# A change to a kernel

A Trainium2 kernel in raw Bass. Each change is traced through the code before it is run; then its result is given, and at the end why.

## The inputs

From the reference program:

~~~python
kernel_name = 'mk_rec_standalone_d1_rec_r8_0dc4d7'
~~~

The reference program's inputs, by name, type and shape:

~~~text
r_x_idx: int32 [2048, 26]
L0_rec_embed_table: float32 [26, 12500, 16]
L0_rec_w1_table: float32 [26, 12500]
L0_rec_w1_bias: float32 [1]
L0_rec_mlp_w1: float32 [416, 400]
L0_rec_mlp_b1: float32 [400]
L0_rec_mlp_w2: float32 [400, 400]
L0_rec_mlp_b2: float32 [400]
L0_rec_mlp_w3: float32 [400, 1]
L0_rec_mlp_b3: float32 [1]
L0_rec_cin_w0: float32 [128, 26, 26]
L0_rec_cin_w1: float32 [128, 128, 26]
L0_rec_cin_w2: float32 [128, 128, 26]
L0_rec_lin_w: float32 [384, 1]
L0_rec_lin_b: float32 [1]
~~~

## The kernel

This version passes the check below. Parts that the changes do not touch are left out, as marked.

~~~python
from contextlib import ExitStack
import numpy as np
import concourse.bass as bass
from concourse import mybir
F32 = mybir.dt.float32
F32R = mybir.dt.float32r
F16 = mybir.dt.float16
I32 = mybir.dt.int32
ALU = mybir.AluOpType
ACT = mybir.ActivationFunctionType
AX = mybir.AxisListType
P = 128
BANK = 512
QUAD = BANK // P
GROUPS = (9, 9, 8)
LOOKS = 4
FIRST_LOOK = 2
LATER = 2
PIECES = 4
EARLY = 18
PER_UNIT = 2
COLS = 98
WIDE = 26
SHARES = 4
def look_tables():
    rows = np.arange(P)[:, None] + P * np.arange(SHARES)[None, :]
    return rows.astype(np.float32), np.broadcast_to(np.arange(WIDE, dtype=np.float32), (P, WIDE))
def pair_tables(f_all, step, low, lin_row):
    first = [sum(GROUPS[:g]) for g in range(3)]
# ... lines 30 to 70 left out
    flat = [np.eye(P, dtype=np.float32), to_sq, cross_sq, put, fm, *look_tables()]
    return pick.reshape(P, -1), np.concatenate([x.reshape(P, -1) for x in flat], axis=1)
def deepfm_cin_kernel(nc, x_idx, rows, w1_bias, mlp_w1, mlp_b1, mlp_w2, mlp_b2, mlp_w3, mlp_b3,
                      cin_w0, cin_w1, cin_w2, lin_w, lin_b, out):
    N, F = x_idx.shape
    R = rows.shape[1]
    D = R - 1
    V = rows.shape[0] // F
    K = cin_w0.shape[0]
    H = mlp_w1.shape[1]
    T = N // P
    HALF = F // 2
    N1, N2, N3 = GROUPS
    F2, F3 = N1, N1 + N2
    NW = sum(n * (n + 1) // 2 for n in GROUPS)
    ROW1 = NW
    NROW = NW + 1
    ORD = [N1 * N1, N2 * N2, N3 * N3]
    X12, X13, X23 = N1 * N2, N1 * N3, N2 * N3
    NX_ = X12 + X13 + X23
    WO = [0, ORD[0], ORD[0] + ORD[1]]
    XO = sum(ORD)
    LINO = XO + NX_
    NCOL = LINO + F
    NC = 3
    LIN = 96
    CK = [P, P, LIN + F]
    NQ = 4
    NU = NQ * NC
    NX = 2
    NPROD = NX + NU
    RING = 3
    C8 = D // 2
    STEP = 32
    LO = 2 * STEP
    HR = H - 3 * P
    REST = LO + HR + 1
    HALF_P = P // 2
    LAST = V - COLS * (P - 1)
    YCOL = BANK - T
    assert COLS * P >= V > COLS * (P - 1) and WIDE * SHARES >= COLS and WIDE * R <= YCOL and K * F <= 2 * COLS * R
    assert K == P and F < STEP and 2 * LO == P and STEP * 3 + F <= NROW < P and NX_ - P - 1 == LIN and D == 16 and N % P == 0 and F == sum(GROUPS) and X12 <= P
    with ExitStack() as ctx:
        def sb(name, shape, dt=F32):
            return ctx.enter_context(nc.sbuf_tensor(name, shape, dt))
        def psum(name):
            return ctx.enter_context(nc.psum_tensor(name, [P, BANK], F32))
        def sem(name):
            return ctx.enter_context(nc.semaphore(name))
        BLOCKS = (("y12", 0, 0, WO[1], True, N2, N1, N2),
# ... lines 121 to 132 left out
        EMB = 3
# ... lines 134 to 161 left out
        LW = COLS * R
# ... lines 163 to 177 left out
        KEY_TILES = T - FIRST_LOOK - 1
# ... lines 179 to 203 left out
        zt_hi = sb("zt_hi", [P, 3 * STEP + P], F32R)
        zt_lo = sb("zt_lo", [P, 3 * STEP + P], F32R)
        m1_hi = sb("m1_hi", [P, C8, H], F32R)
        m1_lo = sb("m1_lo", [P, C8 // 2, H], F32R)
        x_two = sb("x_two", [P, 4, P], F32R)
        m2_raw = sb("m2_raw", [P, 4, H])
        m2_hi = sb("m2_hi", [P, 3, H], F32R)
        m2_lo = sb("m2_lo", [P, 3, H], F32R)
        m2_rest = sb("m2_rest", [REST, H], F32R)
        w3_all = sb("w3_all", [P, H])
        h1 = sb("h1", [P, 3 * P + REST])
        h1t_hi = sb("h1t_hi", [P, 3, P], F32R)
        h1t_lo = sb("h1t_lo", [P, 3, P], F32R)
        h1t_rest = sb("h1t_rest", [REST, P], F32R)
        h2w3 = by_row[:].rearrange("p n w -> p (n w)")[:, 0:H]
        first_all = sb("first_all", [P, F])
        mlp_out = sb("mlp_out", [P, T])
        first = sb("first", [P, T])
        partial = sb("partial", [P, T])
        bias3 = sb("bias3", [P, 3])
        bias = sb("bias", [P, 1])
        y = sb("y", [P, T])
        ones = sb("ones", [P, 1])
        y_dram = [nc.dram_tensor(f"y{n}_scratch", (BLOCKS[n][5] * GROUPS[BLOCKS[n][1]] * BLOCKS[n][6] * BLOCKS[n][7],),
                                 F32).ap() for n in range(len(BLOCKS))]
        yl_dram = nc.dram_tensor("yl_scratch", (F, 2 * NX_), F32).ap()
        key_dram = nc.dram_tensor("key_scratch", (T * LOOKS, P), F16).ap()
        ps_s = [psum(f"ps_s{c}") for c in range(RING)]
        ps_t = psum("ps_t")
        ps_q = [psum("ps_q0"), psum("ps_q1")]
        ps_mlp = psum("ps_mlp")
        ps_y = psum("ps_y")
        idx0_in, idx_in, ix_step, ix_ready = sem("idx0_in"), sem("idx_in"), sem("ix_step"), sem("ix_ready")
        base_ready, tables_in, pick_in = sem("base_ready"), sem("tables_in"), sem("pick_in")
        m2_zeroed = sem("m2_zeroed")
        m1_zeroed, const_ready, moved_zeroed = sem("m1_zeroed"), sem("const_ready"), sem("moved_zeroed")
        w2_in, w1_in, w0_in = [sem(f"w2_in{h}") for h in range(2)], [sem(f"w1_in{h}") for h in range(2)], sem("w0_in")
        lin_in, m1_in, m2_in, small_in = sem("lin_in"), sem("m1_in"), sem("m2_in"), sem("small_in")
        m_done, m_copied, b_done, b_copied = sem("m_done"), sem("m_copied"), sem("b_done"), sem("b_copied")
        ap_ready, bp_ready = sem("ap_ready"), sem("bp_ready")
        t_copied = sem("t_copied")
        y_blocks, yl_block, s_blocks = sem("y_blocks"), sem("yl_block"), sem("s_blocks")
        y_copied, y_stored = sem("y_copied"), [sem(f"y_stored{n}") for n in range(7)]
        moved_in, t_in = [sem(f"moved_in{g}") for g in range(3)], sem("t_in")
        t_step, total_ready = sem("t_step"), sem("total_ready")
        by_row_done, by_row_copied = sem("by_row_done"), sem("by_row_copied")
        za_done, zlin_done = sem("za_done"), sem("zlin_done")
        zw_hi_ready, zw_lo_ready = sem("zw_hi_ready"), sem("zw_lo_ready")
        zt_hi_ready, zt_lo_ready = sem("zt_hi_ready"), sem("zt_lo_ready")
        m1_hi_ready, m2_hi_ready = sem("m1_hi_ready"), sem("m2_hi_ready")
        m1_lo_ready, m2_lo_ready, bias_ready = sem("m1_lo_ready"), sem("m2_lo_ready"), sem("bias_ready")
        look_zeroed, look_in, look_step = sem("look_zeroed"), [sem(f"look_in{i}") for i in range(LOOKS)], sem("look_step")
        look_hi_ready, look_lo_ready = sem("look_hi_ready"), sem("look_lo_ready")
        keys_out, keys_copied, keys_stored = sem("keys_out"), sem("keys_copied"), sem("keys_stored")
        keys_first_in, keys_in = sem("keys_first_in"), [sem(f"keys_in{b}") for b in range(2)]
        one_hot_ready, rows_out = sem("one_hot_ready"), sem("rows_out")
        look_masked, looked = sem("look_masked"), sem("looked")
        gathered = [sem(f"gathered{t}") for t in range(T)]
        gathered_late = sem("gathered_late")
        by_pos_ready = sem("by_pos_ready")
        filled = sem("filled")
        hi_ready = sem("hi_ready")
        lo_ready = sem("lo_ready")
        x32_ready = sem("x32_ready")
        quad_done, q_bank_free = sem("quad_done"), sem("q_bank_free")
        third_done, prod_ready, y_done = sem("third_done"), sem("prod_ready"), sem("y_done")
        tri_prod, tri_added, prod_added, folds = sem("tri_prod"), sem("tri_added"), sem("prod_added"), sem("folds")
        h1_zeroed = sem("h1_zeroed")
        h1_done, h1_ready, h1t_done = sem("h1_done"), sem("h1_ready"), sem("h1t_done")
        h1t_hi_ready, h1t_lo_ready = sem("h1t_hi_ready"), sem("h1t_lo_ready")
        h2_done, mlp_done, row_sums = sem("h2_done"), sem("mlp_done"), sem("row_sums")
        partial_ready, y_ready, out_stored = sem("partial_ready"), sem("y_ready"), sem("out_stored")
        def by_row_ps(n):
            return (ps_mlp, ps_y)[n // 4][:, n % 4 * P:(n % 4 + 1) * P]
        def x_no(t, h):
            return NPROD * t + h
        def s_no(t, u):
            return NPROD * t + NX + u
        def x_bank(t):
            return ps_s[(NU + 1) * t % RING]
        def s_bank(t, u):
            return ps_s[((NU + 1) * t + 1 + u) % RING]
        def looks(t):
            return LOOKS if FIRST_LOOK <= t < T else 0
        def look_no(t, i):
            return LOOKS * (t - FIRST_LOOK) + i
        def look_at(t, slot):
            n = LOOKS * t + slot - LATER
            return (FIRST_LOOK + n // LOOKS, n % LOOKS) if 0 <= n < look_no(T, 0) else None
        def looked_by(t):
            return min(max(LOOKS * t + 1 - LATER, 0), look_no(T, 0))
        LOOK_SPLIT = {3: 0, 5: 1, 7: 2, 9: 3}
        ROWS = {0: 0, 3: 1, 6: 2, 9: 3}
        KEYS = {3: 1, 6: 2, 8: 3}
        PICKED = {3: 0, 6: 1, 9: 2}
        CONSTS = 10
        WARM, WARM_FIRST, WARM_LAST = 8, 4, (4, 4)
        MOVES = [3 + 2, 2 + 2, 1 + 2]
        block = ctx.enter_context(nc.Block())
        def leave(eng, n):
            name, g, c0, col, ab, n_b, n_c, n_d = BLOCKS[n]
            n_a, here = GROUPS[g], {"y12": y12, "y13": y13, "y23": y23}[name]
            run = n_c * n_d
            order = [[run, n_a], [n_a * run, n_b]] if ab else [[run, n_b * n_a]]
            eng.dma_start(bass.AP(y_dram[n].tensor, y_dram[n].offset, order + [[1, run]]),
                          here[:, c0:c0 + run]).then_inc(y_stored[n], 16)
        def move(eng, n):
            name, g, c0, col, ab, n_b, n_c, n_d = BLOCKS[n]
            n_a = GROUPS[g]
            eng.wait_ge(y_stored[n], 16)
            eng.dma_start(moved[0:n_a * n_c, g, col:col + n_b * n_d].rearrange("p (b d) -> p b d", d=n_d),
                          bass.AP(y_dram[n].tensor, y_dram[n].offset,
                                  [[n_d, n_a * n_c], [n_a * n_c * n_d, n_b], [1, n_d]])).then_inc(moved_in[g], 16)
        def move_lin(eng, g, col, n, row, offset, st_a):
            n_a = GROUPS[g]
            eng.dma_start(moved[0:n_a * n_a, g, LINO + col:LINO + col + n],
                          bass.AP(yl_dram.tensor, yl_dram.offset + row * 2 * NX_ + offset,
                                  [[st_a, n_a], [2 * NX_, n_a], [1, n]])).then_inc(moved_in[g], 16)
        @block.sync
        def _(sp):
            by_tile = x_idx.rearrange("(p t) f -> p t f", t=T)
            sp.dma_start(idx_raw[:, 0:1, :], by_tile[:, 0:1, :]).then_inc(idx0_in, 16)
            sp.dma_start(idx_raw[:, 1:T, :], by_tile[:, 1:T, :]).then_inc(idx_in, 16)
            for h in range(2):
                ls = slice(HALF_P * h, HALF_P * (h + 1))
                sp.dma_start(w2[0:HALF_P, ls], cin_w2[0:HALF_P, ls]).then_inc(w2_in[h], 16)
            sp.wait_ge(w2_in[0], 16 * 2)
            for h in range(2):
                ls = slice(HALF_P * h, HALF_P * (h + 1))
                sp.dma_start(w1[0:HALF_P, ls], cin_w1[0:HALF_P, ls]).then_inc(w1_in[h], 16)
                if h == 0:
                    sp.wait_ge(m1_zeroed, 1)
                    by_step = mlp_w1.rearrange("(c e k) h -> e k c h", e=2, k=F)
                    for e in range(2):
                        sp.dma_start(m1_raw[STEP * e:STEP * e + F, :, :], by_step[e]).then_inc(m1_in, 16)
                    sp.dma_start(m1_raw[F:F + 1, C8 - 2, :], mlp_b1.rearrange("(o h) -> o h", o=1)).then_inc(m1_in, 16)
            sp.dma_start(w0, cin_w0).then_inc(w0_in, 16)
            sp.dma_start(tables[:], tables_dram).then_inc(tables_in, 16)
            sp.dma_start(pick[:].rearrange("p e c -> p (e c)").bitcast(F32), pick_dram).then_inc(pick_in, 16)
            sp.wait_ge(m2_zeroed, 1)
            sp.dma_start(m2_raw[:, 0:3, :], mlp_w2[0:3 * P, :].rearrange("(c k) h -> k c h", k=P)).then_inc(m2_in, 16)
            for r in (0, 32, LO):
                sp.dma_start(m2_raw[r:r + HR, 3, :], mlp_w2[3 * P:H, :]).then_inc(m2_in, 16)
            for r in (32, LO):
                sp.dma_start(m2_raw[r + HR:r + HR + 1, 3, :], mlp_b2.rearrange("(o h) -> o h", o=1)).then_inc(m2_in, 16)
            for n, copies in enumerate((1, 1, 1, 2, 2, 3)):
                sp.wait_ge(y_copied, copies)
                leave(sp, n)
            sp.wait_ge(moved_zeroed, 1)
            move(sp, 0)
            move(sp, 1)
            sp.wait_ge(y_stored[6], 16)
            move_lin(sp, 0, F2, N2, 0, 0, N2)
            move_lin(sp, 0, F3, N3, 0, X12, N3)
            move(sp, 2)
            move(sp, 4)
            W = 2 * NX_
            sp.dma_start(t_moved[:, 0, :], bass.AP(yl_dram.tensor, yl_dram.offset + F2 * W + X12,
                                                   [[N3, N1], [W, N2], [1, N3]])).then_inc(t_in, 16)
            sp.dma_start(t_moved[:, 1, :], bass.AP(yl_dram.tensor, yl_dram.offset + X12 + X13,
                                                   [[W, N1], [N3, N2], [1, N3]])).then_inc(t_in, 16)
            sp.wait_ge(keys_copied, 1)
            sp.dma_start(key_dram, key_t[:]).then_inc(keys_stored, 16)
            for g in range(3):
                sp.wait_ge(moved_in[g], 16 * MOVES[g])
            sp.wait_ge(keys_stored, 16)
            sp.dma_start(key_first[:].rearrange("p i n -> p (i n)"),
                         key_dram[LOOKS * FIRST_LOOK:LOOKS * (FIRST_LOOK + 1), :].rearrange(
                             "r n -> (r n)").partition_broadcast(P)).then_inc(keys_first_in, 16)
            sp.wait_ge(look_zeroed, 1)
            for i in range(LOOKS):
                if i == 2:
                    sp.wait_ge(look_zeroed, 2)
                    for n in range(3, 6):
                        sp.wait_ge(y_stored[n], 16)
                at = (F - LOOKS + i) * V
                for r, r_end in ((0, 112), (112, P - 1)):
                    sp.dma_start(look_raw[i][r:r_end, :], rows[at + r * COLS:at + r_end * COLS, :].rearrange(
                        "(p c) r -> p (c r)", c=COLS)).then_inc(look_in[i], 16)
                sp.dma_start(look_raw[i][P - 1:P, 0:LAST * R], rows[at + (P - 1) * COLS:at + V, :].rearrange(
                    "(p c) r -> p (c r)", c=LAST)).then_inc(look_in[i], 16)
# ... lines 385 to 394 left out
        def _(pool):
            pool.iota(row_base[:], pattern=[[V, F]], base=0, channel_multiplier=0).then_inc(base_ready, 1)
            SETUP_STEPS = {16: (m_done, 1), 22: (b_done, 1), 34: (s_blocks, 1), 41: (by_row_done, 1), 47: (za_done, 1)}
            for t in range(T):
# ... lines 399 to 403 left out
                for f in range(F - looks(t)):
                    if F * t + f in SETUP_STEPS:
                        signal, value = SETUP_STEPS[F * t + f]
                        pool.wait_ge(signal, value)
                    if t >= EMB - 1 and f and f % PER_UNIT == 0:
                        behind = s_no(t - EMB, NC + f // PER_UNIT - 1) if t >= EMB else s_no(0, f // PER_UNIT)
                        pool.wait_ge(hi_ready, behind + 1)
# ... lines 411 to 413 left out
        def within(mat, g, width):
            n, s = GROUPS[g], sum(GROUPS[:g])
            base = mat
            return bass.AP(base.tensor, base.offset + s * width + s, [list(base.ap)[0], [width, n], [1, n]])
        def across(mat, g, h, width, swapped=False):
            n, m = GROUPS[g], GROUPS[h]
            s, r = sum(GROUPS[:g]), sum(GROUPS[:h])
            off, st = (r * width + s, [[1, n], [width, m]]) if swapped else (s * width + r, [[width, n], [1, m]])
            return bass.AP(mat.tensor, mat.offset + off, [list(mat.ap)[0]] + st)
        ACROSS = ((0, 1, 0, X12), (0, 2, X12, X13), (1, 2, X12 + X13, X23))
        @block.scalar
        def _(act):
# ... lines 426 to 452 left out
            def sum_first(t):
                act.activation(first_all[:], emb[t % EMB][:, :, D], ACT.Copy,
                               accum_out=first[:, t:t + 1]).then_inc(row_sums, 1)
            def copy_last_early():
                act.wait_ge(gathered[T - 1], 16 * EARLY)
                act.wait_ge(looked, look_no(T - 1, LOOKS))
                for fs in (slice(0, EARLY), slice(F - LOOKS, F)):
                    act.activation(by_pos[:, :, fs], emb[(T - 1) % EMB][:, fs, 0:D].rearrange("p f d -> p d f"), ACT.Copy)
            def copy_last_late():
                fs = slice(EARLY, F - LOOKS)
                act.wait_ge(gathered_late, 16 * (F - LOOKS - EARLY))
                act.activation(by_pos[:, :, fs], emb[(T - 1) % EMB][:, fs, 0:D].rearrange("p f d -> p d f"),
                               ACT.Copy).then_inc(by_pos_ready, 2)
            def copy_by_position(t):
                act.wait_ge(gathered[t], 16 * (F - looks(t)))
                if looks(t):
                    act.wait_ge(looked, look_no(t, LOOKS))
                act.activation(by_pos[:, :, 0:F], emb[t % EMB][:, :, 0:D].rearrange("p f d -> p d f"),
                               ACT.Copy).then_inc(by_pos_ready, 2)
            def x_high(t, h):
                act.wait_ge(filled, x_no(t, NX))
                rs = slice(LO * h, LO * (h + 1))
                act.activation(xt[t % 2][rs, h], x_bank(t)[rs, :].rearrange("p (c n) -> p c n", c=4),
                               ACT.Copy).then_inc(hi_ready, 1)
            def x_full(t):
                act.wait_ge(lo_ready, x_no(t, NX))
                ps = x_bank(t)[:].rearrange("p (c n) -> p c n", c=4)
                act.activation(x32[t % 2][:], ps, ACT.Copy)
                act.activation(x_two[:], ps, ACT.Copy).then_inc(x32_ready, 1)
            def square(t, u):
                q, c = divmod(u, NC)
                ps, k = s_bank(t, u), (P, P, LIN)[c]
                act.wait_ge(filled, s_no(t, u) + 1)
                act.activation(z_hi[0:k, c, :], ps[0:k, :], ACT.Square)
                if c == 2:
                    act.activation(z_hi[LIN:LIN + F, c, :], ps[LIN:LIN + F, :], ACT.Copy)
                if c == 0 and not (t == T - 1 and u == 0):
                    if NQ * t + q >= 2:
                        act.wait_ge(prod_ready, NQ * t + q - 1)
                    act.activation(left[0:k, q % 2, :], ps[0:k, :], ACT.Square)
                act.activation(ps[0:k, :], ps[0:k, :], ACT.Square).then_inc(hi_ready, 1)
            def hidden1(t):
                act.wait_ge(h1_done, t + 1)
                if t == 0:
                    act.wait_ge(const_ready, CONSTS)
                act.activation(h1[:, 0:H], ps_mlp[:, 0:H], ACT.Relu)
                act.activation(h1[:, 3 * P + 32:3 * P + 96 - 32 + HR].rearrange("p (a b) -> p a b", b=HR)[:, 0:3:2, :],
                               ps_mlp[:, 3 * P:H].unsqueeze(1).to_broadcast([P, 2, HR]),
                               ACT.Relu).then_inc(h1_ready, 1)
            def hidden1_high(t):
                act.wait_ge(h1t_done, t + 1)
                act.activation(h1t_rest[:], ps_mlp[0:REST, 3 * P:BANK], ACT.Copy)
                act.activation(h1t_hi[:], ps_mlp[:, 0:3 * P].rearrange("p (c n) -> p c n", c=3),
                               ACT.Copy).then_inc(h1t_hi_ready, 1)
            def look_high(i):
                act.wait_ge(look_in[i], 48)
                act.activation(look_hi[i][:], look_raw[i][:], ACT.Copy).then_inc(look_hi_ready, 1)
            def tile(t):
                for u in range(NC, NU):
                    if u == NU - 2 and t + 1 < T - 1:
                        copy_by_position(t + 1)
                    square(t, u)
                    if u == NU - 1 and t + 1 == T - 1:
                        copy_last_early()
                        copy_last_late()
                    if t == 0 and u in LOOK_SPLIT:
                        look_high(LOOK_SPLIT[u])
                    if u == 5:
# ... lines 521 to 523 left out
            def start_tile(t):
                x_high(t, 0)
                x_high(t, 1)
                square(t, 0)
                x_full(t)
                square(t, 1)
                square(t, 2)
                sum_first(t)
# ... lines 532 to 589 left out
        def _(dve):
            dve.wait_ge(base_ready, 1)
            for n, ts in enumerate((slice(0, 1), slice(1, T))):
# ... lines 593 to 595 left out
                dve.wait_ge(ix_step, 2 * n + 1)
                dve.scalar_tensor_tensor(idx_wrap[:, ts], idx_raw[:, ts], float(V - 1), idx_wrap[:, ts], ALU.min,
                                         ALU.add).then_inc(ix_step, 1)
                dve.wait_ge(ix_step, 2 * n + 2)
                dve.scalar_tensor_tensor(row_ix[:, ts], idx_wrap[:, ts], 0.0,
                                         row_base[:].unsqueeze(1).to_broadcast([P, ts.stop - ts.start, F]),
                                         ALU.max, ALU.add).then_inc(ix_ready, 1)
            MAGIC = 12582912.0
            look_base = row_base[:, F - LOOKS:F].unsqueeze(1).to_broadcast([P, T, LOOKS])
# ... lines 605 to 646 left out
            for c in range(C8 // 2):
                low = dve.tensor_tensor(m1_lo[0:LO, c], m1_raw[0:LO, 2 * c, :], m1_hi[0:LO, 2 * c, :].bitcast(F32),
                                        ALU.subtract)
            low.then_inc(m1_lo_ready, 1)
            dve.wait_ge(m1_hi_ready, 2)
            for c in range(C8 // 2):
                low = dve.tensor_tensor(m1_lo[LO:P, c], m1_raw[0:LO, 2 * c + 1, :],
                                        m1_hi[0:LO, 2 * c + 1, :].bitcast(F32), ALU.subtract)
            low.then_inc(m1_lo_ready, 1)
            dve.wait_ge(w0_in, 16)
            for g, h, c, n in ACROSS:
                dve.tensor_tensor(ap_[:, XO + c:XO + c + n].rearrange("p (i j) -> p i j", j=GROUPS[h]),
                                  across(w0, g, h, F), across(w0, g, h, F, True), ALU.add).then_inc(ap_ready, 1)
            dve.wait_ge(m2_hi_ready, 1)
            for c in range(3):
                low = dve.tensor_tensor(m2_lo[:, c], m2_raw[:, c, :], m2_hi[:, c].bitcast(F32), ALU.subtract)
            low.then_inc(m2_lo_ready, 1)
            dve.wait_ge(m2_hi_ready, 2)
            dve.tensor_tensor(m2_rest[32:32 + HR + 1], m2_raw[32:32 + HR + 1, 3, :],
                              m2_rest[32:32 + HR + 1].bitcast(F32), ALU.subtract).then_inc(m2_lo_ready, 1)
            dve.wait_ge(small_in, 16 * 4)
            dve.tensor_reduce(bias[:], bias3[:], AX.X, ALU.add).then_inc(bias_ready, 1)
            def x_low(t, h):
                dve.wait_ge(hi_ready, x_no(t, h) + 1)
                rs, to = slice(LO * h, LO * (h + 1)), slice(LO * (1 - h), LO * (2 - h))
                dve.tensor_tensor(xt[t % 2][to, h], x_bank(t)[rs, :].rearrange("p (c n) -> p c n", c=4),
                                  xt[t % 2][rs, h].bitcast(F32), ALU.subtract).then_inc(lo_ready, 1)
            def z_low(t, u):
                k = CK[u % NC]
                dve.wait_ge(hi_ready, s_no(t, u) + 1)
                ps = s_bank(t, u)[0:k, :]
                z = dve.tensor_tensor(z_lo[0:k, u % NC, :], ps, z_hi[0:k, u % NC, :].bitcast(F32), ALU.subtract)
                if t == T - 1 and u == 0:
                    dve.wait_ge(prod_ready, NQ * t - 1)
                    dve.tensor_scalar(left[0:k, 0, :], ps, 1.0, None, ALU.mult).then_inc(lo_ready, 1)
                else:
                    z.then_inc(lo_ready, 1)
            def times_left(t, q):
                dve.wait_ge(quad_done, NQ * t + q + 1)
                ps = ps_q[q % 2][0:NROW, :]
                dve.tensor_tensor(ps if q else acc[0][0:NROW, :], ps, left[0:NROW, q % 2, :],
                                  ALU.mult).then_inc(prod_ready, 1)
                if q == 0:
                    dve.nop().then_inc(q_bank_free, 1)
            def sum_of(q):
                return acc[q % 2] if q < NQ - 1 else prod_sum
            def add_product(t, q):
                dve.wait_ge(prod_ready, NQ * t + q + 1)
                if q == 3:
                    dve.wait_ge(tri_added, t + 1)
                    dve.wait_ge(q_bank_free, NQ * t + q)
                    if t:
                        dve.wait_ge(folds, t)
                dve.tensor_tensor(sum_of(q)[0:NROW, :], ps_q[q % 2][0:NROW, :], acc[(q - 1) % 2][0:NROW, :],
                                  ALU.add).then_inc(q_bank_free, 1)
            def times_third(t):
                dve.wait_ge(third_done, t + 1)
                dve.tensor_tensor(ps_t[0:NROW, :], ps_t[0:NROW, :], x32[t % 2][0:NROW].rearrange("p c n -> p (c n)"),
                                  ALU.mult).then_inc(tri_prod, 1)
            def add_third(t):
                s = acc[(NQ - 2) % 2][0:NROW, :]
                dve.wait_ge(tri_prod, t + 1)
                dve.wait_ge(q_bank_free, NQ * t + NQ - 1)
                dve.tensor_tensor(s, ps_t[0:NROW, :], s, ALU.add).then_inc(tri_added, 1)
            def fold(t):
                dve.wait_ge(q_bank_free, NQ * t + NQ)
                if t:
                    dve.wait_ge(y_done, t)
                dve.tensor_reduce(folded[0:NROW, :], prod_sum[0:NROW, :].rearrange("p (j n) -> p n j", j=QUAD), AX.X,
                                  ALU.add).then_inc(folds, 1)
            def hidden1_low(t):
                dve.wait_ge(h1t_hi_ready, t + 1)
                dve.tensor_tensor(h1t_rest[0:HR], ps_mlp[0:HR, 3 * P:BANK], h1t_rest[0:HR].bitcast(F32),
                                  ALU.subtract)
                dve.tensor_tensor(h1t_lo[:], ps_mlp[:, 0:3 * P].rearrange("p (c n) -> p c n", c=3),
                                  h1t_hi[:].bitcast(F32), ALU.subtract).then_inc(h1t_lo_ready, 1)
            def hidden2(t):
                dve.wait_ge(h2_done, t + 1)
                dve.scalar_tensor_tensor(h2w3, ps_mlp[:, 0:H], 0.0, w3_all[:], ALU.max, ALU.mult,
                                         accum_out=mlp_out[:, t:t + 1]).then_inc(mlp_done, 1)
            def tile(t):
                for u in range(NC, NU):
                    q = u // NC - 1
                    if u % NC == 2:
                        times_left(t, q)
                    z_low(t, u)
                    if u == NU - 1 and t + 1 < T - 1:
                        x_low(t + 1, 0)
                    if u % NC == 2 and q:
                        add_product(t, q)
                    if u == 7:
                        hidden1_low(t)
                    if t == 0 and u - 2 in LOOK_SPLIT:
                        look_low(LOOK_SPLIT[u - 2])
                    if u in PICKED and look_at(t, PICKED[u]):
                        pick_row(*look_at(t, PICKED[u]))
                    if u in KEYS and look_at(t, KEYS[u]):
                        keys_to_one_hot(*look_at(t, KEYS[u]))
            def start_last():
                t = T - 1
                times_left(t - 1, NQ - 1)
                times_third(t - 1)
                add_third(t - 1)
                hidden2(t - 1)
                x_low(t, 0)
                x_low(t, 1)
                z_low(t, 0)
                z_low(t, 1)
                add_product(t - 1, NQ - 1)
                z_low(t, 2)
                fold(t - 1)
            def start_tile(t):
                if look_at(t - 1, LOOKS - 1):
                    pick_row(*look_at(t - 1, LOOKS - 1))
                x_low(t, 1)
                z_low(t, 0)
                if look_at(t, 0):
                    keys_to_one_hot(*look_at(t, 0))
                z_low(t, 1)
                times_third(t - 1)
                add_third(t - 1)
                times_left(t - 1, NQ - 1)
                z_low(t, 2)
                hidden2(t - 1)
                add_product(t - 1, NQ - 1)
                fold(t - 1)
            def look_low(i):
                dve.wait_ge(look_hi_ready, i + 1)
                for p in range(PIECES):
                    cs = slice(LW * p // PIECES, LW * (p + 1) // PIECES)
                    low = dve.tensor_tensor(look_lo[i][:, cs], look_raw[i][:, cs], look_hi[i][:, cs].bitcast(F32),
                                            ALU.subtract)
                low.then_inc(look_lo_ready, 1)
            def keys_to_one_hot(t, i):
                if i == 0 and t == FIRST_LOOK:
                    dve.wait_ge(keys_first_in, 16)
                elif i == 0 and t in (FIRST_LOOK + 1, FIRST_LOOK + 3):
                    dve.wait_ge(keys_in[(t - FIRST_LOOK) // 2], 16)
                n = look_no(t, i)
                keys = key_first[:, i:i + 1, :] if t == FIRST_LOOK else key_row[:, t - FIRST_LOOK - 1, i:i + 1, :]
                if n >= 2:
                    dve.wait_ge(rows_out, n - 1)
                for j in range(SHARES):
                    hot = dve.tensor_scalar(one_hot[n % 2][:, j, :], keys[:, 0, :], share_row[:, j:j + 1], None,
                                            ALU.is_equal)
                hot.then_inc(one_hot_ready, 1)
            def pick_row(t, i):
                n = look_no(t, i)
                dve.wait_ge(rows_out, n + 1)
                if t >= EMB:
                    dve.wait_ge(by_pos_ready, 2 * (t - EMB + 1))
                    dve.wait_ge(row_sums, t - EMB + 1)
                by_place = ps_y[:, 0:WIDE * R].rearrange("p (c r) -> p c r", r=R)
                dve.scalar_tensor_tensor(by_place, place.unsqueeze(2).to_broadcast([P, WIDE, R]),
                                         look_place[:, t, i:i + 1], by_place, ALU.is_equal,
                                         ALU.mult).then_inc(look_masked, 1)
                dve.wait_ge(look_masked, n + 1)
                dve.tensor_reduce(emb[t % EMB][:, F - LOOKS + i, :], by_place.rearrange("p c r -> p r c"), AX.X,
                                  ALU.add).then_inc(looked, 1)
            dve.wait_ge(b_copied, 2)
            for g, h, c, n in ACROSS:
                dve.tensor_tensor(bp[:, XO + c:XO + c + n].rearrange("p (i j) -> p i j", j=GROUPS[h]),
                                  across(b_a, g, h, F + 1), across(b_a, g, h, F + 1, True),
                                  ALU.add).then_inc(bp_ready, 1)
            for space in (w1_space, m1_space):
                dve.memset(space[96:P, :].rearrange("p (i w) -> p i w", w=LW)[:, :, LAST * R:LW],
                           0.0).then_inc(look_zeroed, 1)
            dve.wait_ge(s_blocks, 1)
            for g, ps in enumerate((ps_q[0], ps_q[1], ps_t)):
                dve.wait_ge(moved_in[g], 16 * MOVES[g])
                dve.tensor_tensor(total[0:ORD[g], g, :], ps[0:ORD[g], 0:NCOL], moved[0:ORD[g], g, :],
                                  ALU.add).then_inc(total_ready, 1)
            dve.wait_ge(t_copied, 1)
            dve.wait_ge(t_in, 16 * 2)
            dve.tensor_tensor(t_part[:], t_own[:], t_moved[:, 0, :], ALU.add).then_inc(t_step, 1)
            dve.wait_ge(t_step, 1)
            dve.wait_ge(const_ready, CONSTS)
            dve.tensor_tensor(t_pad[:, LIN + F3:LIN + F], t_part[:], t_moved[:, 1, :], ALU.add).then_inc(t_step, 1)
            x_low(0, 0)
            x_low(0, 1)
            dve.wait_ge(zw_hi_ready, 2)
            for c, k in ((1, P), (2, LIN)):
                dve.scalar_tensor_tensor(zw_lo[0:k, c, 0:NROW], by_row_ps(c + 3)[0:k, 0:NROW], 0.5,
                                         zw_hi[0:k, c, 0:NROW].bitcast(F32), ALU.mult,
                                         ALU.subtract).then_inc(zw_lo_ready, 1)
            dve.wait_ge(zt_hi_ready, 1)
            dve.scalar_tensor_tensor(zt_lo[0:X12, 3 * STEP + F3:3 * STEP + F], t_pad[:, LIN + F3:LIN + F], 0.5,
                                     zt_hi[0:X12, 3 * STEP + F3:3 * STEP + F].bitcast(F32), ALU.mult,
                                     ALU.subtract).then_inc(zt_lo_ready, 1)
            dve.wait_ge(zw_hi_ready, 3)
            dve.tensor_tensor(zw_lo[LIN:LIN + F, 2, 0:NW], ps_q[0][LIN:LIN + F, 0:NW],
                              zw_hi[LIN:LIN + F, 2, 0:NW].bitcast(F32), ALU.subtract).then_inc(zw_lo_ready, 1)
            z_low(0, 0)
            z_low(0, 1)
            dve.wait_ge(zw_hi_ready, 4)
            dve.tensor_tensor(zw_lo[:, 0, 0:NROW], ps_t[:, 0:NROW], zw_hi[:, 0, 0:NROW].bitcast(F32),
                              ALU.subtract).then_inc(zw_lo_ready, 1)
            z_low(0, 2)
            for t in range(T):
                tile(t)
                if t + 1 < T - 1:
                    start_tile(t + 1)
                elif t + 1 < T:
                    start_last()
            dve.wait_ge(third_done, T)
            dve.wait_ge(folds, T - 1)
            dve.wait_ge(q_bank_free, NQ * T - 1)
            dve.tensor_tensor(acc[1][0:NROW, :], ps_t[0:NROW, :], x32[(T - 1) % 2][0:NROW].rearrange("p c n -> p (c n)"),
                              ALU.mult).then_inc(tri_added, 1)
            dve.wait_ge(quad_done, NQ * T)
            dve.tensor_tensor(prod_sum[0:NROW, :], ps_q[(NQ - 1) % 2][0:NROW, :], left[0:NROW, (NQ - 1) % 2, :],
                              ALU.mult).then_inc(prod_ready, 1)
            hidden2(T - 1)
            dve.wait_ge(row_sums, T)
            dve.wait_ge(mlp_done, T)
            dve.wait_ge(bias_ready, 1)
# ... lines 863 to 868 left out
        def _(pe):
# ... lines 870 to 888 left out
            def swapped(mat, c, n, m):
                return mat[:, c:c + n * m].rearrange("p (a b) -> p b a", b=m)
            pe.matmul(ps_mlp[0:X12, 0:NX_], ap_[:, X1:X2], bp[:, X1:XE], start=True, stop=False)
            pe.matmul(ps_mlp[0:X12, X12:NX_], bp[:, X1:X2], ap_[:, X2:XE], start=False, stop=True).then_inc(y_blocks, 1)
# ... lines 893 to 912 left out
            def wait_for_bank(t, n):
                t0, n0 = divmod((NU + 1) * t + n - RING, NU + 1)
                if t0 >= 0:
                    pe.wait_ge(lo_ready, NPROD * t0 + NX + n0)
            def x_all(t):
                wait_for_bank(t, 0)
                pe.wait_ge(by_pos_ready, 2 * (t + 1))
                for c in range(4):
                    mm = pe.transpose(x_bank(t)[:, c * P:(c + 1) * P],
                                      by_pos[:, 4 * c:4 * c + 4, :].rearrange("p d f -> p (d f)"), ident)
                mm.then_inc(filled, NX)
            def picked(t, u):
                q, c = divmod(u, NC)
                h, e = divmod(q, 2)
                wait_for_bank(t, 1 + u)
                if u == RING - 1:
                    pe.wait_ge(x32_ready, t + 1)
                if c == 0:
                    pe.wait_ge(lo_ready, x_no(t, h) + 1)
                pe.matmul(s_bank(t, u)[0:CK[c], :], pick[:, e, c * P:c * P + CK[c]], xt[t % 2][:, h],
                          start=True, stop=True).then_inc(filled, 1)
            def main(t, u):
# ... lines 935 to 946 left out
                if c == 1:
                    if q == 0 and t:
                        pe.wait_ge(tri_added, t)
                    w = slice(STEP * (3 - q), STEP * (3 - q) + P)
# ... lines 951 to 957 left out
            def sum_products(t):
                if looked_by(t + 1):
                    pe.wait_ge(looked, looked_by(t + 1))
                pe.wait_ge(folds, t + 1)
                pe.matmul(ps_y[:, YCOL + t:YCOL + t + 1], folded[0:NROW, :], ones[0:NROW, :],
                          start=True, stop=True).then_inc(y_done, 1)
            def sum_last():
                t = T - 1
                pe.wait_ge(looked, look_no(T - 1, LOOKS))
                parts = ((acc[(NQ - 2) % 2], NROW, q_bank_free, NQ * T - 1), (acc[1], NROW, tri_added, T),
                         (prod_sum, NROW, prod_ready, NQ * T))
                for n, (mat, k, signal, value) in enumerate(parts):
                    pe.wait_ge(signal, value)
                    for j in range(QUAD):
                        mm = pe.matmul(ps_y[:, YCOL + t:YCOL + t + 1], mat[0:k, j * P:(j + 1) * P], ones[0:k, :],
                                       start=(n == 0 and j == 0), stop=(n == 2 and j == QUAD - 1))
                mm.then_inc(y_done, 1)
            def keep_warm(ps, times):
                for n in range(times):
                    pe.matmul(ps[:, 0:H], m1_hi[:, 0, 0:P], m1_hi[:, 1, :], start=True, stop=True)
            def hidden1_whole(t):
                if t:
                    pe.wait_ge(mlp_done, t)
                x = xt[t % 2]
                pe.wait_ge(lo_ready, x_no(t, 1) + 1)
                for c in range(C8):
                    pe.matmul(ps_mlp[:, 0:H], x[:, c % 2, c // 2, :], m1_hi[:, c, :], start=(c == 0), stop=False)
            def hidden1(t):
                if t == 0:
                    pe.wait_ge(m1_lo_ready, 2)
                if t < T - 1:
                    hidden1_whole(t)
                pe.wait_ge(x32_ready, t + 1)
                for c in range(C8 // 2):
                    mm = pe.matmul(ps_mlp[:, 0:H], x_two[:, c, :], m1_lo[:, c, :], start=False,
                                   stop=(c == C8 // 2 - 1))
                mm.then_inc(h1_done, 1)
            def hidden1_transposed(t):
                pe.wait_ge(h1_ready, t + 1)
                for c, k in ((0, P), (1, P), (2, P), (3, REST)):
                    mm = pe.transpose(ps_mlp[0:k, c * P:(c + 1) * P], h1[:, c * P:c * P + k], ident)
                mm.then_inc(h1t_done, 1)
            def hidden2(t):
                if t == 0:
                    pe.wait_ge(m2_hi_ready, 2)
                    pe.wait_ge(m2_lo_ready, 2)
                pe.wait_ge(h1t_lo_ready, t + 1)
                for c in range(3):
                    pe.matmul(ps_mlp[:, 0:H], h1t_lo[:, c, :], m2_hi[:, c, :], start=(c == 0), stop=False)
                    pe.matmul(ps_mlp[:, 0:H], h1t_hi[:, c, :], m2_lo[:, c, :], start=False, stop=False)
                    pe.matmul(ps_mlp[:, 0:H], h1t_hi[:, c, :], m2_hi[:, c, :], start=False, stop=False)
                mm = pe.matmul(ps_mlp[:, 0:H], h1t_rest[:], m2_rest[:], start=False, stop=True)
                mm.then_inc(h2_done, 1)
            def look_rows(t, i):
                n = look_no(t, i)
                if n < LOOKS:
                    pe.wait_ge(look_lo_ready, i + 1)
                if n:
                    pe.wait_ge(looked, n)
                pe.wait_ge(one_hot_ready, n + 1)
                for j in range(SHARES):
                    ws = slice(j * WIDE * R, min((j + 1) * WIDE, COLS) * R)
                    o = ps_y[:, 0:ws.stop - ws.start]
                    pe.matmul(o, one_hot[n % 2][:, j, :], look_hi[i][:, ws], start=(j == 0), stop=False)
                    mm = pe.matmul(o, one_hot[n % 2][:, j, :], look_lo[i][:, ws], start=False, stop=(j == SHARES - 1))
                mm.then_inc(rows_out, 1)
            x_all(0)
            blocks = [(0, WO[0], ORD[0]), (1, WO[1], ORD[1]), (2, WO[2], ORD[2]), (3, LINO, F),
                      (4, XO, P), (5, XO + P, NX_ - P)]
            pe.wait_ge(y_copied, 4)
            pe.wait_ge(t_copied, 1)
            for n, col, k in blocks:
                if n != 3:
                    o, j = by_row_ps(n)[0:k, ROW1:NROW], n if n < 3 else n - 1
                    pe.matmul(o, ap_[:, col:col + k], lin[:, 0:1], start=(n % 4 == 0), stop=False)
                    pe.matmul(o, ident[0:k, 0:k], fm[0:k, j:j + 1], start=False, stop=False)
            pe.wait_ge(m1_hi_ready, 2)
            keep_warm(ps_s[2], WARM)
            for g in range(3):
                pe.wait_ge(total_ready, g + 1)
                for n, col, k in (blocks[0], blocks[3], blocks[2], blocks[1], blocks[5], blocks[4]):
                    mm = pe.matmul(by_row_ps(n)[0:k, 0:NW], total[0:ORD[g], g, col:col + k], to_sq[0:ORD[g], g, 0:NW],
                                   start=False, stop=(g == 2 and n in (1, 4)))
            mm.then_inc(by_row_done, 1)
            pe.wait_ge(pick_in, 16)
            for u in range(NC):
                picked(0, u)
            pe.wait_ge(by_row_copied, 6)
            pe.wait_ge(t_step, 2)
            zlin = ps_q[0][0:LIN + F, 0:NW]
            pe.matmul(zlin, put[0:F, :], by_row[0:F, 3, 0:NW], start=True, stop=False)
            pe.matmul(zlin, t_pad[:], cross_sq[0:X12, 0, 0:NW], start=False, stop=True).then_inc(zlin_done, 1)
            za = ps_t[:, 0:NROW]
            for g in range(3):
                pe.matmul(za, to_sq[0:ORD[g], g, :], by_row[0:ORD[g], g, 0:NROW], start=(g == 0), stop=False)
            pe.matmul(za, cross_sq[:, 0, :], by_row[:, 4, 0:NROW], start=False, stop=False)
            pe.matmul(za, cross_sq[0:NX_ - P, 1, :], by_row[0:NX_ - P, 5, 0:NROW], start=False,
                      stop=True).then_inc(za_done, 1)
            keep_warm(ps_mlp, WARM_FIRST)
            pe.wait_ge(zw_lo_ready, 4)
            pe.wait_ge(zt_lo_ready, 1)
            for t in range(T):
                after = t + 1 if t + 1 < T else None
                for u in range(NU):
                    more = after is not None and after < T - 1
                    if more and u == 11:
                        picked(after, 0)
                    main(t, u)
                    if more and u == 9:
                        x_all(after)
                    if u + NC < NU:
                        picked(t, u + NC)
                    if u == 2:
                        hidden1(t)
                    if u == 3 and t:
                        sum_products(t - 1)
                    if u == 4:
                        hidden1_transposed(t)
                    if u == 8 and after is None:
                        hidden2(t)
                    if u in ROWS and look_at(t, ROWS[u]):
                        look_rows(*look_at(t, ROWS[u]))
                if after is None:
                    sum_last()
                elif after < T - 1:
                    hidden2(t)
                    picked(after, 1)
                    picked(after, 2)
                else:
                    hidden2(t)
                    wait_for_bank(after, 1)
                    free = s_bank(after, 0)
                    keep_warm(free, WARM_LAST[0])
                    x_all(after)
                    keep_warm(free, WARM_LAST[1])
                    picked(after, 0)
                    picked(after, 1)
                    hidden1_whole(after)
                    picked(after, 2)
def kernel(**inputs):
    import numpy as np
    import concourse.bacc as bacc
    from concourse.bass_utils import run_bass_kernel_spmd
    nc = bacc.Bacc("TRN2", target_bir_lowering=False, num_devices=1)
    emb = np.ascontiguousarray(inputs["L0_rec_embed_table"])
    first = np.ascontiguousarray(inputs["L0_rec_w1_table"])
    fields, vocab, dim = emb.shape
    arrays = {"x_idx": np.ascontiguousarray(inputs["r_x_idx"]),
              "rows": np.concatenate([emb.reshape(fields * vocab, dim), first.reshape(fields * vocab, 1)], axis=1)}
    for name in ("w1_bias", "mlp_w1", "mlp_b1", "mlp_w2", "mlp_b2", "mlp_w3", "mlp_b3",
                 "cin_w0", "cin_w1", "cin_w2", "lin_w", "lin_b"):
        arrays[name] = np.ascontiguousarray(inputs["L0_rec_" + name])
    w1 = arrays["mlp_w1"]
    arrays["mlp_w1"] = np.ascontiguousarray(w1.reshape(fields, dim, -1).transpose(1, 0, 2)).reshape(w1.shape)
    args = [nc.dram_tensor(k, a.shape, mybir.dt.from_np(a.dtype), kind="ExternalInput").ap() for k, a in arrays.items()]
    out = nc.dram_tensor("out", (arrays["x_idx"].shape[0], 1), F32, kind="ExternalOutput").ap()
    deepfm_cin_kernel(nc, *args, out)
    return run_bass_kernel_spmd(nc, [arrays], core_ids=[0]).results[0]["out"]
~~~

## The check

Each version is built for the chip and then run in the instruction-level simulator with its race detector on. The run must end, and the outputs must be finite and agree with the reference within bounds. A version can fail by a data race, a semaphore race, a deadlock, NaN or inf, wrong values, a read of memory that it has not written, or a refusal by the build. The simulator fills memory that was never written with NaN and refuses most reads of bytes that still belong to an earlier tile.

## Change 1, to the kernel above

~~~diff
--- before.py
+++ after.py
@@ -291,7 +291,7 @@
             n = LOOKS * t + slot - LATER
             return (FIRST_LOOK + n // LOOKS, n % LOOKS) if 0 <= n < look_no(T, 0) else None
         def looked_by(t):
-            return min(max(LOOKS * t + 1 - LATER, 0), look_no(T, 0))
+            return min(max(LOOKS * t + 2 - LATER, 0), look_no(T, 0))
         LOOK_SPLIT = {3: 0, 5: 1, 7: 2, 9: 3}
         ROWS = {0: 0, 3: 1, 6: 2, 9: 3}
         KEYS = {3: 1, 6: 2, 8: 3}
@@ -734,6 +734,8 @@
                         x_low(t + 1, 0)
                     if u % NC == 2 and q:
                         add_product(t, q)
+                    if u == 4 and 0 < t < T - 1:
+                        fold(t - 1)
                     if u == 7:
                         hidden1_low(t)
                     if t == 0 and u - 2 in LOOK_SPLIT:
@@ -769,7 +771,6 @@
                 z_low(t, 2)
                 hidden2(t - 1)
                 add_product(t - 1, NQ - 1)
-                fold(t - 1)
             def look_low(i):
                 dve.wait_ge(look_hi_ready, i + 1)
                 for p in range(PIECES):
@@ -1069,7 +1070,7 @@
                         picked(t, u + NC)
                     if u == 2:
                         hidden1(t)
-                    if u == 3 and t:
+                    if u == 6 and t:
                         sum_products(t - 1)
                     if u == 4:
                         hidden1_transposed(t)
~~~

### Trace

1. The hunks:
 - `looked_by`: `+ 1` becomes `+ 2`; touches the `looked` count awaited before writing `ps_y`.
 - DVE `tile`: adds `fold(t - 1)` at `u == 4` for `0 < t < T - 1`; touches `prod_sum`, `folded`, `q_bank_free`, `y_done`, `folds`.
 - DVE `start_tile`: drops `fold(t - 1)` with its waits.
 - PE loop: `sum_products(t - 1)` moves from `u == 3` to `u == 6`; touches `folded`, `ps_y`, `looked`, `folds`, `y_done`.

2. Hunk 1 with hunk 4. `look_at(t, slot)` gives n = 4t + slot - 2. PE issues slots by `ROWS = {0: 0, 3: 1, 6: 2, 9: 3}`, and `sum_products` stands before `look_rows` in the same u. At tile 1, u 6, looks up to n = 3 are issued, so all picks from `ps_y` are over at `looked` 4; new `looked_by(1)` is 4 + 2 - 2 = 4. At tile 3 the last look is n = 11 and the wait is 12. At tile T-2 the last valid n is 4T-9, and the wait is 4T-8 = `look_no(T, 0)`. At T-1, `min` holds it at 4T-8. The old +1 matched u 3, where slot 1 had not been issued. The count agrees everywhere.

3. Can VectorE touch the `ps_y` bank while `sum_products` writes it? The next pick, n = 4t, opens with `dve.wait_ge(rows_out, n + 1)`, and that increment sits on the last matmul of `look_rows` at u 6, after `sum_products`. The Trainium skill's TensorE page says matmuls start and complete in program order, so the pick follows the sum. Earlier picks are finished by `looked` 4t, whose increment is on the reduce that reads `by_place`. No conflict.

4. Does `start=True` in `sum_products` break an open group? `look_rows` issues its eight matmuls without a gap, from j = 0 to `stop`, and `sum_products` falls between two calls. The PSUM page says the flag clears bits, not data, so the earlier y columns from `YCOL` keep their values; `WIDE * R` = 442 <= `YCOL` keeps the columns apart.

5. Hunk 2, trip count. `start_tile` runs for tiles 1 to T-2, so the removed folds were 0 to T-3. The new guard gives the same set. `start_last` still folds T-2. Total T-1, which the tail asks with `dve.wait_ge(folds, T - 1)`.

6. `fold(t - 1)` waits `q_bank_free` 4t. Each tile before the last gives one from the `nop` in `times_left(t, 0)` and three from `add_product`. Could tile t's `nop` meet that wait? `times_left(t, 0)` is at u 5, after the fold at u 4. Only all 4t earlier increments suffice, including `add_product(t - 1, 3)`, which writes `prod_sum`. The read is ordered.

7. The removed waits also ordered later DVE work. `add_product(t - 1, 3)` reads `acc[0]` and `ps_q[1]`; the first later writer printed on this queue is `times_left(t, 0)` into `acc[0]` at u 5. The fold with its `q_bank_free` wait is issued at u 4, so that ordering remains. The next `prod_sum` write, `add_product(t, 3)`, has `dve.wait_ge(folds, t)`, met by the moved fold. For t = T-2 it is in `start_last`, after tile T-2's fold.

8. `folded`: fold(t-1) waits `y_done` t-1, raised by `sum_products(t - 2)` in tile t-1 at u 6. The value cannot come from a later sum, since `sum_products(t - 1)` needs `folds` t. Reader and writer alternate. At `start_last`, fold(T-2) needs `y_done` T-2, given by PE in tile T-2 at u 6. Closed.

9. Deadlock? PE at u 6 needs `folds` t (DVE u 4) and `looked` 4t (slot 1 picked at DVE u 6). By then PE has issued `picked(t, 9)`, `hidden1`, `hidden1_transposed`, and slot 1's rows at u 3. DVE up to its u 6 needs `z_low` 3 to 6, `quad_done` 4t+1 from u 0-2, and `rows_out` 4t. Slot 1's one-hot is at DVE u 3, before the fold. The pick's `by_pos_ready` need, look tile t+1, is 2(t-1), already past. Slot 2's one-hot, needed by PE after the sum, follows on DVE u 6. At T-1 the need is `folds` T-1 from `start_last`. No cycle in the printed lines; the ACT lines at `u == 5` are partly left out, and `h1_done` and `h1t_done` are produced at u 2 and u 4, before the moved sum.

10. `main`, the final `y` lines and the declarations of `folded` and `prod_sum` are left out. The printed waiters on `folds` and `y_done` keep their totals: T-1 folds, T sums.

11. Forecast: no fault found. The riskiest access is the `ps_y` write at u 6, closed by `looked_by` rising to 4t together with the `rows_out` wait of the next pick; the moved fold remains ahead of `times_left(t, 0)`. A pass is expected.

Verdict before the run: it passes the check (chance of passing: 94 in 100).

### Result

The version passed the check. It also gave the right result on a Trainium2 chip.

## Why change 1 passed

A near version failed with a data race:

~~~text
PsumBankConflict: PSUM bank conflict (core 0): PE WRITE(ps_y) and the earlier DVE WRITE(ps_y) both use PSUM bank 7, partitions 0-31, and nothing orders them: the earlier instruction is DVE instruction #137 and engine PE is only synchronized with DVE instructions through #136.
[cut]
~~~

From that version to this one:

~~~diff
--- before.py
+++ after.py
@@ -292,5 +292,5 @@
             return (FIRST_LOOK + n // LOOKS, n % LOOKS) if 0 <= n < look_no(T, 0) else None
         def looked_by(t):
-            return min(max(LOOKS * t + 1 - LATER, 0), look_no(T, 0))
+            return min(max(LOOKS * t + 2 - LATER, 0), look_no(T, 0))
         LOOK_SPLIT = {3: 0, 5: 1, 7: 2, 9: 3}
         ROWS = {0: 0, 3: 1, 6: 2, 9: 3}
~~~

The place where it could most easily break is the `ps_y` bank. At `u == 6`, `sum_products(t - 1)` writes it after slot 1's rows have been issued at u 3, and VectorE picks slot 1 (n = 4t - 1) from the same bank at its own u 6.

The line that keeps it right is `return min(max(LOOKS * t + 2 - LATER, 0), look_no(T, 0))`. In tile t PE waits for `looked` 4t, so the `tensor_reduce` of pick n = 4t - 1, which carries the increment, is done. The next pick, n = 4t, waits on `rows_out` from a `look_rows` issued after the sum.

The near version kept `+ 1`, hence a wait of 4t - 1: only picks through n = 4t - 2 were covered. Its message shows a PE write of `ps_y` against DVE write #137, with PE synchronised through #136. Likely #137 is the mask write `by_place` of slot 1's pick. #136 is likely `z_low(t, 6)` just before it, which `wait_for_bank` of `picked(t, 9)` awaits.

The deciding rule is in the PSUM page and the message: two engines may not use one bank and quadrant at once unordered. The code supplies the count. The moved fold is still ahead of `times_left(t, 0)`, so `acc[0]` stays ordered.

The trace in hindsight. The forecast was right. Step 2 decided it: at tile 1 looks through n = 3 are issued, so `looked` must reach 4, and the new line gives 4 + 2 - 2 = 4. Step 3 closed the other side, the next pick, with `rows_out`. Steps 9 and 10 rested partly on left-out lines (the ACT work at `u == 5`, `main`, the final `y` lines); the run settles that these hide no cycle and no race for this change. The near version's run confirms that step 2's off-by-one was the real risk.

To carry over. When a PE write to a PSUM bank shared with VectorE moves later in a software-pipelined loop, recount how many VectorE users of that bank have been issued by then, and raise the awaited count to match. Also check that the next VectorE user waits on something issued after the write.
